# A change to a kernel

A Trainium2 kernel in Tile for eight cores. Each change is traced through the code before it is run; then its result is given, and at the end why.

## The inputs

From the reference program:

~~~python
kernel_name = 'mk_flamingo_gated_d1_seqx_r8_b3f39c'
~~~

The reference program's inputs, by name, type and shape, before any split over the cores:

~~~text
x: bfloat16 [16, 128, 256]
ctx_2048: bfloat16 [16, 128, 256]
g_xattn: bfloat16 [1]
g_ffn: bfloat16 [1]
L0_xattn_ssm_kernel: bfloat16 [16, 256]
L0_xattn_D: bfloat16 [16]
L0_ffn_w_router: bfloat16 [256, 32]
L0_ffn_corr_bias: bfloat16 [32]
L0_ffn_gate_w: bfloat16 [32, 256, 176]
L0_ffn_up_w: bfloat16 [32, 256, 176]
L0_ffn_down_w: bfloat16 [32, 176, 256]
L0_ffn_sh_gate_w: bfloat16 [256, 352]
L0_ffn_sh_up_w: bfloat16 [256, 352]
L0_ffn_sh_down_w: bfloat16 [352, 256]
~~~

## The kernel

This version passes the check below. Lines that stand in the diff are not repeated here, as marked.

~~~python
import numpy as np
import concourse.bass as bass
from concourse import mybir
from concourse.kernels.custom_comms.operand import get_peer_info
from concourse.libnrt import PhysicalAddress, logical_to_physical_core_id
dt = mybir.dt
ALU = mybir.AluOpType
ACT = mybir.ActivationFunctionType
AX = mybir.AxisListType
ET = mybir.EngineType
F32, F32R, BF16, F16, I32 = dt.float32, dt.float32r, dt.bfloat16, dt.float16, dt.int32
E, M, H = 32, 176, 256
EPS = 1e-5
SKIP = 64
ALLC = ("core_a", "core_b", "hbm")
def input_shard_spec():
    return {
        "x": (None, ALLC, None),
        "ctx_2048": (None, ALLC, None),
        "L0_xattn_ssm_kernel": (ALLC, None),
        "L0_xattn_D": (ALLC,),
    }
# ... lines 23 to 46 stand in the diff
    ):
        kpad = cp.tile([2, 384], BF16, name="kpad")
# ... lines 49 to 79 stand in the diff
        nc.sync.dma_start(out=shg[:], in_=ins["L0_ffn_sh_gate_w"].rearrange("(p k) m -> p k m", k=2))
# ... lines 81 to 215 stand in the diff
        pr = sp.tile([128, 16, 6], F32, name="pr")
        nc.vector.tensor_tensor(pr[:, :, 0:3], s4[:, :, 0:3], s4[:, :, 1:4], ALU.add)
        nc.vector.tensor_tensor(pr[:, :, 3:5], s4[:, :, 0:2], s4[:, :, 2:4], ALU.add)
        nc.vector.tensor_tensor(pr[:, :, 5:6], s4[:, :, 0:1], s4[:, :, 3:4], ALU.add)
        gs = sp.tile([128, 16], F32, name="gs")
        nc.vector.tensor_reduce(gs[:], pr[:], AX.X, ALU.max)
        m8 = sp.tile([128, 2, 8], F32, name="m8")
        for h in range(2):
            nc.vector.max(m8[:, h], gs[:, 8 * h:8 * h + 8])
        low = sp.tile([128, 16], F32, name="low")
        nc.vector.tensor_tensor(low[:].rearrange("p (h g) -> p h g", h=2), gs[:].rearrange("p (h g) -> p h g", h=2), m8[:, :, 3:4].broadcast_to([128, 2, 8]), ALU.is_lt)
        mk = sp.tile([128, 2, E], F32, name="mk")
        nc.vector.scalar_tensor_tensor(mk[:].rearrange("p h (g f) -> p (h g) f", f=4), low[:].unsqueeze(2).broadcast_to([128, 16, 4]), -1e30, s4, ALU.mult, ALU.add)
        m6 = sp.tile([128, 2, 8], F32, name="m6")
        for h in range(2):
# ... lines 231 to 257 stand in the diff
            g_ = wp.tile([128, 2, 2, M], BF16, name=f"gw{c}")
            u_ = wp.tile([128, 2, 2, M], BF16, name=f"uw{c}")
            d_ = wp.tile([128, 3, H], BF16, name=f"dw{c}")
            gw.append(g_); uw.append(u_); dw.append(d_)
            for s in range(2):
                slot = offs[0:1, 2 * c + s:2 * c + s + 1]
                o = nc.values_load(slot, engines=(ET.SP,), skip_runtime_bounds_check_because=why)
                op = nc.values_load(slot, engines=(ET.Pool,), skip_runtime_bounds_check_because=why)
                def ld(eng, dst, src):
                    eng.dma_start(out=dst, in_=src, bounds_check="skip_entire_dma")
                for t_, nm_ in ((g_, "L0_ffn_gate_w"), (u_, "L0_ffn_up_w")):
# ... lines 269 to 345 stand in the diff
                def mask(r):
                    return get_peer_info(peer(r), peer(0)).peer_dma_mask
                r = arm.logical % 8
# ... lines 349 to 359 stand in the diff
~~~

## The check

Each version is built for the chip and then run in the instruction-level simulator with its race detector on. The run must end, and the outputs must be finite and agree with the reference within bounds. A version can fail by a data race, a semaphore race, a deadlock, NaN or inf, wrong values, a read of memory that it has not written, or a refusal by the build. The simulator fills memory that was never written with NaN and refuses most reads of bytes that still belong to an earlier tile. Tile gives a tile its slot at its first write; tiles of one tag take their slots in the order in which the code first writes them, while other ready work may be reordered; a deadlock over slots is found when the kernel is built. The race detector takes semaphore waits and drains, with what follows from them, as order. Queue order serves between TensorE's matmuls and transposes, except in the row-tile case below; on another engine it does not order a compute instruction's write after an earlier compute instruction's read, whatever the distance. It also counts as data races, when nothing orders them, two engines on one PSUM bank and 32-partition quadrant, reads included; two matmuls from different row tiles of one tiling mode into one bank and quadrant; and two Pool instructions in which different Q7 cores both read or both write the same 16 partitions, the cores being counted from each operand's start partition. A wait on an engine's compute instruction covers its earlier compute instructions. Most reads of SBUF or PSUM bytes last written under another tensor's name are refused, padding included.

## Change 1, to the kernel above

~~~diff
--- before.py
+++ after.py
@@ -23,24 +23,29 @@
 def sub(ap, offset, dims):
     return bass.AP(ap.tensor, ap.offset + offset, [list(ap.ap[0])] + [list(d) for d in dims])
 def constants():
+    import ml_dtypes
     eye = np.eye(128, dtype=np.float32)
-    tri = np.triu(np.ones((128, 128), np.float32), 1)
-    iota = np.broadcast_to(np.arange(32, dtype=np.float32), (128, 32))
-    ev = np.broadcast_to(np.arange(128, dtype=np.float32)[:, None], (128, 2))
-    import ml_dtypes
-    return np.concatenate([eye, eye[:, ::-1], tri, iota, ev], axis=1).astype(ml_dtypes.bfloat16)
+    desc = np.broadcast_to(SKIP - np.arange(E, dtype=np.float32), (128, E))
+    col = (SKIP - np.arange(128, dtype=np.float32))[:, None]
+    first = np.concatenate([eye, eye[:, ::-1]], axis=1)
+    second = np.concatenate([desc, np.concatenate([col, col], axis=1)], axis=1)
+    return first.astype(ml_dtypes.bfloat16), second.astype(ml_dtypes.bfloat16)
 def kernel(tc, ins, outs):
+    with tc.manual_schedule():
+        emit(tc, ins, outs)
+def emit(tc, ins, outs):
     nc = tc.nc
     x, ctx = ins["x"], ins["ctx_2048"]
     out = outs[0]
-    cst_np = constants()
-    cst_d = nc.inline_tensor(cst_np, name="consts")
-    gat = nc.dram_tensor("gathered", [16, 128, 256], BF16)
+    c1_np, c2_np = constants()
+    c1_d = nc.inline_tensor(c1_np, name="consts1")
+    c2_d = nc.inline_tensor(c2_np, name="consts2")
+    gats = [nc.dram_tensor(f"gathered{r}", [16, 16, 256], BF16) for r in range(1, 8)]
     with (
         tc.sbuf_pool(name="const", bufs=1) as cp,
         tc.sbuf_pool(name="wts", bufs=1) as wp,
         tc.sbuf_pool(name="work", bufs=1) as sp,
-        tc.sbuf_pool(name="ring", bufs=3) as rp,
+        tc.sbuf_pool(name="ring", bufs=4) as rp,
         tc.psum_pool(name="big", bufs=4) as pg,
         tc.psum_pool(name="small", bufs=2) as pt,
         tc.psum_pool(name="accs", bufs=1) as pa,
@@ -49,31 +54,31 @@
         nc.vector.memset(kpad[:], 0.0)
         warm = cp.tile([128, 512], BF16, name="warm")
         nc.vector.memset(warm[:], 0.0)
+        epsc = cp.tile([128, 1], F32, name="epsc")
+        nc.vector.memset(epsc[:], EPS)
+        c1 = cp.tile([128, 256], BF16, name="c1")
+        c2 = cp.tile([128, E + 2], BF16, name="c2")
         xs = sp.tile([128, 2, 256], BF16, name="xs")
+        xr = sp.tile([128, 2, 256], BF16, name="xr")
         cs = sp.tile([128, 2, 256], BF16, name="cs")
-        cst = cp.tile([128, cst_np.shape[1]], BF16, name="cst")
-        nc.sync.dma_start(out=cs[:, 0], in_=ctx[:, 0:8, :])
-        nc.scalar.dma_start(out=cst[:], in_=cst_d[:, :])
+        nc.scalar.dma_start(out=c1[:], in_=c1_d[:, :])
+        nc.sync.dma_start(out=cs[:], in_=ctx.rearrange("b (g r) l -> (b g) r l", r=2))
         nc.sync.dma_start(out=kpad[:, 127:383], in_=ins["L0_xattn_ssm_kernel"][:, :])
-        nc.scalar.dma_start(out=xs[:, 0], in_=x[:, 0:8, :])
-        nc.sync.dma_start(out=cs[:, 1], in_=ctx[:, 8:16, :])
-        nc.scalar.dma_start(out=xs[:, 1], in_=x[:, 8:16, :])
+        nc.sync.dma_start(out=xs[:], in_=x.rearrange("b (g r) l -> (b g) r l", r=2))
         dsk = cp.tile([128, 2], BF16, name="dsk")
         nc.gpsimd.dma_start(out=dsk[:], in_=ins["L0_xattn_D"][:].partition_broadcast(128))
         gx = cp.tile([128, 2], BF16, name="gx")
         nc.gpsimd.dma_start(out=gx[:, 0:1], in_=ins["g_xattn"][:].partition_broadcast(128))
         nc.gpsimd.dma_start(out=gx[:, 1:2], in_=ins["g_ffn"][:].partition_broadcast(128))
-        bias = cp.tile([128, E], BF16, name="bias")
-        nc.gpsimd.dma_start(out=bias[:], in_=ins["L0_ffn_corr_bias"][:].partition_broadcast(128))
-        wr = cp.tile([128, 2, E], BF16, name="wr")
-        nc.gpsimd.dma_start(out=wr[:], in_=ins["L0_ffn_w_router"].rearrange("(p k) e -> p k e", k=2))
-        idb, flip, tri = cst[:, 0:128], cst[:, 128:256], cst[:, 256:384]
-        iota, ev = cst[:, 384:416], cst[:, 416:417]
+        idb, flip = c1[:, 0:128], c1[:, 128:256]
+        desc, col = c2[:, 0:E], c2[:, E:E + 1]
         hank = cp.tile([128, 2, 256], BF16, name="hank")
         toep = cp.tile([128, 2, 256], F32R, name="toep")
         for h in range(2):
             src = kpad[h:h + 1, :]
             nc.sync.dma_start(out=hank[:, h], in_=bass.AP(src.tensor, src.offset, [list(src.ap[0]), [1, 128], [1, 256]]))
+        for h in range(2):
+            nc.sync.dma_start(out=xr[:, h], in_=x[:, 8 * h:8 * h + 8, :])
         shg = wp.tile([128, 2, 352], BF16, name="shg")
         shu = wp.tile([128, 2, 352], BF16, name="shu")
         shd = wp.tile([128, 3, H], BF16, name="shd")
@@ -81,135 +86,198 @@
         nc.sync.dma_start(out=shu[:], in_=ins["L0_ffn_sh_up_w"].rearrange("(p k) m -> p k m", k=2))
         for b, (o, w) in enumerate(((0, 112), (112, 128), (240, 112))):
             nc.sync.dma_start(out=shd[0:w, b], in_=ins["L0_ffn_sh_down_w"][o:o + w])
-        epsc = cp.tile([128, 1], F32, name="epsc")
-        nc.vector.memset(epsc[:], EPS)
+        def warmup(n):
+            for _ in range(n):
+                w_ = pg.tile([128, 512], F32, name="gu")
+                nc.tensor.matmul(w_[:], warm[:, 0:128], warm[:], start=True, stop=True)
         dum = cp.tile([128, 1], F32, name="dum")
-        nc.scalar.activation(dum[:], epsc[:], ACT.Silu)
+        nc.scalar.activation(dum[:], epsc[:], ACT.Sqrt)
+        warmup(7)
+        kt = sp.tile([128, 2, 256], BF16, name="kt")
+        qt = sp.tile([128, 2, 256], F32, name="qt")
+        def transposed(dst, src, dtype, ident):
+            tp = pt.tile([128, 2, 2, 128], dtype, name="tp")
+            for c in range(2):
+                for r in range(2):
+                    nc.tensor.transpose(tp[:, c, r], src[:, r, 128 * c:128 * c + 128], ident)
+            for c in range(2):
+                nc.scalar.copy(dst[:, c].rearrange("s (p r) -> s r p", r=2), tp[:, c])
+        transposed(kt, cs, BF16, idb)
+        warmup(3)
+        mv = sp.tile([128, 2, 2], F32, name="mv")
+        for r in range(2):
+            st = sp.tile([128, 6], F32, name=f"st{r}")
+            nc.vector.bn_stats(st[:], xs[:, r])
+            nc.vector.bn_aggr(mv[:, r], st[:])
+        sd = sp.tile([128, 2], F32, name="sd")
+        nc.scalar.activation(sd[:].unsqueeze(2), mv[:, :, 1:2], ACT.Sqrt, bias=epsc[:])
+        rs = sp.tile([128, 2], F32, name="rs")
+        nc.vector.reciprocal(rs[:], sd[:])
+        nm = sp.tile([128, 2], F32, name="nm")
+        nc.vector.scalar_tensor_tensor(nm[:].unsqueeze(2), mv[:, :, 0:1], -1.0, rs[:].unsqueeze(2), ALU.mult, ALU.mult)
         idf = cp.tile([128, 128], F32, name="idf")
         nc.gpsimd.tensor_copy(idf[:], idb)
+        kvs = [[sp.tile([128, 1024], F32R, name=f"kv{h}{c}") for c in range(2)] for h in range(2)]
+        def head_cols(t, c, h):
+            return t[:, c].rearrange("s (b h i) -> s b h i", h=2, i=8)[:, :, h]
+        def make_kv(eng, h, c):
+            k3 = head_cols(kt, c, h)
+            eng.tensor_tensor(
+                kvs[h][c][:].rearrange("p (i b j) -> p i b j", i=8, j=8),
+                k3.rearrange("p b i -> p i b").unsqueeze(3).broadcast_to([128, 8, 16, 8]),
+                k3.unsqueeze(1).broadcast_to([128, 8, 16, 8]),
+                ALU.mult,
+            )
+        make_kv(nc.vector, 0, 0)
+        make_kv(nc.gpsimd, 0, 1)
+        q = sp.tile([128, 2, 256], F32, name="q")
+        for r in range(2):
+            nc.scalar.activation(q[:, r], xs[:, r], ACT.Identity, bias=nm[:, r:r + 1], scale=rs[:, r:r + 1])
+        def make_toep(h):
+            tt = pt.tile([128, 256], F32, name="tp")
+            nc.tensor.matmul(tt[:], flip, hank[:, h], start=True, stop=True)
+            nc.vector.scalar_tensor_tensor(toep[:, h, 0:128], idb, dsk[:, h:h + 1], tt[:, 0:128], ALU.mult, ALU.add)
+            nc.scalar.copy(toep[:, h, 128:256], tt[:, 128:256])
+        make_toep(0)
+        warmup(2)
+        transposed(qt, q, F32, idf[:])
+        ys, ps = {}, {}
+        def conv(h, t):
+            for n in range(2):
+                sl = slice(512 * n, 512 * n + 512)
+                y = pg.tile([128, 512], F32, name="gu")
+                for s in range(t + 1):
+                    o = 128 * (t - s)
+                    nc.tensor.matmul(y[:], toep[:, h, o:o + 128], kvs[h][s][:, sl], start=(s == 0), stop=(s == t))
+                ys[h, t, n] = y
+        def times_q(h, t, n, via_pool=False):
+            if (h, t) not in ps:
+                ps[h, t] = sp.tile([128, 1024], F32R, name=f"p{h}{t}")
+            y, p = ys[h, t, n], ps[h, t]
+            q3 = head_cols(qt, t, h).rearrange("p b i -> p i b")[:, 4 * n:4 * n + 4]
+            eng = nc.vector
+            if via_pool:
+                yc = sp.tile([128, 512], F32, name=f"yc{h}{t}{n}")
+                nc.scalar.copy(yc[:], y[:])
+                y, eng = yc, nc.gpsimd
+            eng.tensor_tensor(
+                p[:, 512 * n:512 * n + 512].rearrange("p (i b j) -> p i b j", i=4, j=8),
+                y[:].rearrange("p (i b j) -> p i b j", i=4, j=8),
+                q3.unsqueeze(3).broadcast_to([128, 4, 16, 8]),
+                ALU.mult,
+            )
+        x1p = [pa.tile([128, 256], F32, name=f"x1p{h}") for h in range(2)]
+        def sum_heads(h, t, n):
+            for i in range(4 * n, 4 * n + 4):
+                nc.tensor.matmul(x1p[h][:, 128 * t:128 * t + 128], ps[h, t][:, 128 * i:128 * i + 128], idr[:], start=False, stop=(i == 7 and t == 1))
+        def residual(h):
+            nc.tensor.matmul(x1p[h][:], idb, xr[:, h], start=True, stop=False)
+        conv(0, 0)
+        times_q(0, 0, 0)
+        times_q(0, 0, 1)
+        make_toep(1)
+        make_kv(nc.vector, 1, 0)
+        conv(0, 1)
+        tg = cp.tile([128, 2], F32, name="tg")
+        nc.scalar.activation(tg[:], gx[:], ACT.Tanh)
         idr = cp.tile([128, 128], F32R, name="idr")
-        nc.gpsimd.tensor_copy(idr[:], idb)
+        nc.gpsimd.tensor_scalar(idr[:], idb, tg[:, 0:1], None, ALU.mult)
+        nc.scalar.activation(dum[:], epsc[:], ACT.Sqrt)
+        make_kv(nc.gpsimd, 1, 1)
+        times_q(0, 1, 0)
+        times_q(0, 1, 1)
+        residual(0)
+        sum_heads(0, 0, 0)
+        sum_heads(0, 0, 1)
+        conv(1, 0)
+        sum_heads(0, 1, 0)
+        sum_heads(0, 1, 1)
+        bias = cp.tile([128, E], BF16, name="bias")
+        wr = cp.tile([128, 2, E], BF16, name="wr")
+        nc.gpsimd.dma_start(out=wr[:], in_=ins["L0_ffn_w_router"].rearrange("(p k) e -> p k e", k=2))
+        nc.gpsimd.dma_start(out=bias[:], in_=ins["L0_ffn_corr_bias"][:].partition_broadcast(128))
+        nc.gpsimd.dma_start(out=c2[:], in_=c2_d[:, :])
+        times_q(1, 0, 0)
+        times_q(1, 0, 1, via_pool=True)
         idh = cp.tile([128, 128], F16, name="idh")
         nc.gpsimd.tensor_copy(idh[:], idb)
-        neg = cp.tile([128, 1], BF16, name="neg")
-        nc.gpsimd.memset(neg[:], -float(SKIP))
-        one = cp.tile([128, 1], BF16, name="one")
-        nc.gpsimd.memset(one[:], 1.0)
+        onem = cp.tile([128, 128], BF16, name="onem")
+        nc.gpsimd.memset(onem[:], 1.0)
         comb = sp.tile([128, 2, 128], BF16, name="comb")
         nc.gpsimd.memset(comb[:], 0.0)
         bias2 = cp.tile([128, E], F32, name="bias2")
         nc.gpsimd.tensor_scalar(bias2[:], bias[:], 2.0, None, ALU.mult)
-        tg = cp.tile([128, 2], F32, name="tg")
+        colf = cp.tile([128, 1], F32, name="colf")
+        nc.gpsimd.tensor_copy(colf[:], col)
+        conv(1, 1)
         x1s = sp.tile([128, 2, 256], F32, name="x1s")
         xn = sp.tile([128, 2, 256], F16, name="xn")
-        kts, qts = [], []
-        for h in range(2):
-            kt = sp.tile([128, 2, 128], BF16, name=f"kt{h}")
-            tp = pt.tile([128, 256], BF16, name="tp")
-            for c in range(2):
-                nc.tensor.transpose(tp[:, 128 * c:128 * c + 128], cs[:, h, 128 * c:128 * c + 128], idb)
-            nc.scalar.copy(kt[:].rearrange("p c f -> p (c f)"), tp[:])
-            kts.append(kt)
-        mv = sp.tile([128, 2, 2], F32, name="mv")
-        for h in range(2):
-            st = sp.tile([128, 6], F32, name=f"st{h}")
-            nc.vector.bn_stats(st[:], xs[:, h])
-            nc.vector.bn_aggr(mv[:, h], st[:])
-        ve = sp.tile([128, 2], F32, name="ve")
-        nc.vector.tensor_scalar(ve[:].unsqueeze(2), mv[:, :, 1:2], EPS, None, ALU.add)
-        gi = sp.tile([128, 2], I32, name="gi")
-        nc.vector.tensor_scalar(gi[:], ve[:].bitcast(I32), 1, None, ALU.logical_shift_right)
-        rs = sp.tile([128, 2], F32, name="rs")
-        nc.vector.tensor_scalar(rs[:].bitcast(I32), gi[:], -1, 0x5F3759DF, ALU.mult, ALU.add)
-        nt = sp.tile([128, 2], F32, name="nt")
-        for _ in range(3):
-            nc.gpsimd.tensor_tensor(nt[:], rs[:], rs[:], ALU.mult)
-            nc.gpsimd.tensor_tensor(nt[:], nt[:], ve[:], ALU.mult)
-            nc.gpsimd.tensor_scalar(nt[:], nt[:], -0.5, 1.5, ALU.mult, ALU.add)
-            nc.gpsimd.tensor_tensor(rs[:], rs[:], nt[:], ALU.mult)
-        nm = sp.tile([128, 2], F32, name="nm")
-        nc.gpsimd.tensor_tensor(nm[:].unsqueeze(2), mv[:, :, 0:1], rs[:].unsqueeze(2), ALU.mult)
-        nc.gpsimd.tensor_scalar(nm[:], nm[:], -1.0, None, ALU.mult)
-        kvs = []
-        for h in range(2):
-            kv = []
-            for c in range(2):
-                v = sp.tile([128, 1024], F32R, name=f"kv{h}{c}")
-                k3 = kts[h][:, c].rearrange("p (b i) -> p b i", i=8)
-                (nc.gpsimd if (h, c) == (1, 1) else nc.vector).tensor_tensor(
-                    v[:].rearrange("p (i b j) -> p i b j", i=8, j=8),
-                    k3.rearrange("p b i -> p i b").unsqueeze(3).broadcast_to([128, 8, 16, 8]),
-                    k3.unsqueeze(1).broadcast_to([128, 8, 16, 8]),
-                    ALU.mult,
-                )
-                kv.append(v)
-            kvs.append(kv)
-        for h in range(2):
-            tt = pt.tile([128, 256], F32, name="tp")
-            nc.tensor.matmul(tt[:], flip, hank[:, h], start=True, stop=True)
-            nc.vector.scalar_tensor_tensor(toep[:, h, 0:128], idb, dsk[:, h:h + 1], tt[:, 0:128], ALU.mult, ALU.add)
-            nc.scalar.copy(toep[:, h, 128:256], tt[:, 128:256])
-        for h in range(2):
-            q = sp.tile([128, 256], F32, name=f"q{h}")
-            nc.scalar.activation(q[:], xs[:, h], ACT.Identity, bias=nm[:, h:h + 1], scale=rs[:, h:h + 1])
-            qt = sp.tile([128, 2, 128], F32, name=f"qt{h}")
-            tp = pt.tile([128, 256], F32, name="tp")
-            for c in range(2):
-                nc.tensor.transpose(tp[:, 128 * c:128 * c + 128], q[:, 128 * c:128 * c + 128], idf[:])
-            nc.scalar.copy(qt[:].rearrange("p c f -> p (c f)"), tp[:])
-            qts.append(qt)
-        nc.scalar.activation(tg[:], gx[:], ACT.Tanh)
-        nc.scalar.activation(dum[:], tg[:, 0:1], ACT.Square)
-        nc.scalar.activation(dum[:], dum[:], ACT.Sqrt)
+        xnt = sp.tile([128, 2, 256], F16, name="xnt")
         sd2 = sp.tile([128, 2], F32, name="sd2")
         rs2 = sp.tile([128, 2], F32, name="rs2")
-        for h in range(2):
-            kv = kvs[h]
-            x1p = pa.tile([128, 256], F32, name=f"x1p{h}")
-            for t in range(2):
-                p = rp.tile([128, 1024], F32R, name="p")
-                for n in range(2):
-                    sl = slice(512 * n, 512 * n + 512)
-                    y = pg.tile([128, 512], F32, name="gu")
-                    for s in range(t + 1):
-                        o = 128 * (t - s)
-                        nc.tensor.matmul(y[:], toep[:, h, o:o + 128], kv[s][:, sl], start=(s == 0), stop=(s == t))
-                    q3 = qts[h][:, t].rearrange("p (b i) -> p i b", i=8)[:, 4 * n:4 * n + 4]
-                    nc.vector.tensor_tensor(
-                        p[:, sl].rearrange("p (i b j) -> p i b j", i=4, j=8),
-                        y[:].rearrange("p (i b j) -> p i b j", i=4, j=8),
-                        q3.unsqueeze(3).broadcast_to([128, 4, 16, 8]),
-                        ALU.mult,
-                    )
-                for i in range(8):
-                    lhs = p[:, 128 * i:128 * i + 128]
-                    nc.tensor.matmul(x1p[:, 128 * t:128 * t + 128], lhs, idr[:], start=(i == 0), stop=(i == 7))
-            nc.vector.scalar_tensor_tensor(x1s[:, h], x1p[:], tg[:, 0:1], xs[:, h], ALU.mult, ALU.add)
+        mv2 = [sp.tile([128, 2], F32, name=f"mv2{h}") for h in range(2)]
+        def norm_stats(h):
             st = sp.tile([128, 6], F32, name=f"st2{h}")
-            nc.vector.bn_stats(st[:], x1s[:, h])
-            mv2 = sp.tile([128, 2], F32, name=f"mv2{h}")
-            nc.vector.bn_aggr(mv2[:], st[:])
-            nc.scalar.activation(sd2[:, h:h + 1], mv2[:, 1:2], ACT.Sqrt, bias=epsc[:])
+            nc.vector.bn_stats(st[:], x1p[h][:])
+            nc.vector.bn_aggr(mv2[h][:], st[:])
+            nc.scalar.activation(sd2[:, h:h + 1], mv2[h][:, 1:2], ACT.Sqrt, bias=epsc[:])
+        def norm_apply(h):
             nc.vector.reciprocal(rs2[:, h:h + 1], sd2[:, h:h + 1])
-            nc.vector.tensor_scalar(xn[:, h], x1s[:, h], mv2[:, 0:1], rs2[:, h:h + 1], ALU.subtract, ALU.mult)
-        nc.scalar.activation(dum[:], sd2[:, 1:2], ACT.Silu)
-        xnt = sp.tile([128, 2, 256], F16, name="xnt")
-        combT = sp.tile([128, 256], BF16, name="combT")
-        sel = sp.tile([128, 32], BF16, name="sel")
-        offs = sp.tile([1, 33], I32, name="offs")
-        for h in range(2):
+            nc.vector.tensor_scalar(xn[:, h], x1p[h][:], mv2[h][:, 0:1], rs2[:, h:h + 1], ALU.subtract, ALU.mult)
+        def norm_transpose(h):
             tp = pt.tile([128, 2, 128], F16, name="tp")
             for k in range(2):
                 nc.tensor.transpose(tp[:, k], sub(xn[:], h * 256 + k, [[2, 128]]), idh[:])
-            (nc.scalar.copy if h == 0 else nc.vector.tensor_copy)(xnt[:, :, 128 * h:128 * h + 128], tp[:])
+            return tp
         lg = pt.tile([128, 2, E], F32, name="tp")
-        for h in range(2):
+        def logits(h):
             for k in range(2):
                 nc.tensor.matmul(lg[:, h], xnt[:, k, 128 * h:128 * h + 128], wr[:, k], start=(k == 0), stop=(k == 1))
+        times_q(1, 1, 0)
+        norm_stats(0)
+        times_q(1, 1, 1)
+        residual(1)
+        sum_heads(1, 0, 0)
+        sum_heads(1, 1, 0)
+        sum_heads(1, 0, 1)
+        norm_apply(0)
+        sum_heads(1, 1, 1)
+        tp0 = norm_transpose(0)
+        nc.scalar.copy(xnt[:, :, 0:128], tp0[:])
+        logits(0)
+        norm_stats(1)
+        nc.scalar.activation(dum[:], sd2[:, 1:2], ACT.Silu)
+        norm_apply(1)
+        tp1 = norm_transpose(1)
+        nc.vector.tensor_copy(xnt[:, :, 128:256], tp1[:])
+        logits(1)
         th = sp.tile([128, 2, E], F32, name="th")
         nc.scalar.activation(th[:], lg[:], ACT.Tanh, scale=0.5)
         sc = sp.tile([128, 2, E], F32, name="sc")
         nc.gpsimd.tensor_scalar(sc[:], th[:], 0.5, 0.5, ALU.mult, ALU.add)
+        for h in range(2):
+            nc.scalar.copy(x1s[:, h], x1p[h][:])
+        acc = [pa.tile([128, 256], F32, name=f"x1p{h}") for h in range(2)]
+        def gate_up(w, lhs):
+            gu = pg.tile([128, 512], F32, name="gu")
+            for f, g in ((0, 0), (256, 1)):
+                for k in range(2):
+                    nc.tensor.matmul(gu[0:w, f:f + 256], lhs(g, k), xnt[:, k], start=(k == 0), stop=(k == 1))
+            sil = rp.tile([128, 256], BF16, name="sil")
+            nc.scalar.activation(sil[0:w], gu[0:w, 0:256], ACT.Silu)
+            return gu, sil
+        def down_mm(a, w, rows, first, last):
+            for h in range(2):
+                nc.tensor.matmul(acc[h][:], a[0:w, 128 * h:128 * h + 128], rows, start=first, stop=last)
+        pending = []
+        for b, (o, w) in enumerate(((0, 112), (112, 128), (240, 112))):
+            gu, sil = gate_up(w, lambda g, k: (shg, shu)[g][:, k, o:o + w])
+            up = rp.tile([128, 256], BF16, name="up")
+            nc.scalar.copy(up[0:w], gu[0:w, 256:512])
+            a = sp.tile([128, 256], BF16, name=f"sha{b}")
+            nc.gpsimd.tensor_tensor(a[0:w], up[0:w], sil[0:w], ALU.mult)
+            pending.append((a, w, shd[0:w, b]))
+        closing = pending.pop()
         sfc = sp.tile([128, 2, E], F32, name="sfc")
         nc.vector.tensor_tensor(sfc[:], th[:], bias2[:].unsqueeze(1).broadcast_to([128, 2, E]), ALU.add)
         s4 = sfc[:].rearrange("p h (g f) -> p (h g) f", f=4)
@@ -231,27 +299,41 @@
             nc.vector.max(m6[:, h], mk[:, h])
         for h in range(2):
             nc.vector.scalar_tensor_tensor(comb[:, h, 0:E], mk[:, h], m6[:, h, 5:6], sc[:, h], ALU.is_ge, ALU.mult)
-        oc = pt.tile([128, 40], F32, name="tp")
-        for h in range(2):
-            nc.tensor.matmul(oc[:, 0:1], comb[:, h], one[:], start=(h == 0), stop=(h == 1))
-        act = sp.tile([128, 1], BF16, name="act")
-        nc.vector.tensor_scalar(act[:], oc[:, 0:1], 0.0, None, ALU.is_gt)
-        actf = sp.tile([128, 1], F32, name="actf")
-        nc.vector.tensor_scalar(actf[:], oc[:, 0:1], 0.0, None, ALU.is_gt)
-        ps = pt.tile([128, 1], F32, name="tp")
-        nc.tensor.matmul(ps[:], tri, act[:], start=True, stop=True)
-        pos = sp.tile([128, 1], F32, name="pos")
-        nc.vector.tensor_copy(pos[:], ps[:])
-        nc.vector.tensor_scalar(sel[:], iota, pos[:], actf[:], ALU.is_equal, ALU.mult)
-        ob = pt.tile([128, 40], F32, name="tp")
-        nc.tensor.matmul(ob[:, 0:32], ev.broadcast_to([128, 128]), sel[:], start=True, stop=False)
-        nc.tensor.matmul(ob[:, 0:32], neg[:].broadcast_to([128, 128]), sub(sel[:], 0, [[2, 16], [0, 2]]), start=False, stop=True)
-        nc.tensor.matmul(ob[:, 32:33], one[:].broadcast_to([128, 128]), act[:], start=True, stop=True)
-        nc.vector.tensor_scalar(offs[:], ob[0:1, 0:33], float(SKIP), None, ALU.add)
-        tp = pt.tile([128, 2, 128], BF16, name="tp")
-        for h in range(2):
-            nc.tensor.transpose(tp[:, h], comb[:, h], idb)
-        nc.scalar.copy(combT[:].rearrange("p (h t) -> p h t", h=2), tp[:])
+        oc = pt.tile([128, E], F32, name="tp")
+        for h in range(2):
+            nc.tensor.matmul(oc[:], onem[:], comb[:, h, 0:E], start=(h == 0), stop=(h == 1))
+        combT = sp.tile([128, 256], BF16, name="combT")
+        tpc = pt.tile([128, 2, 128], BF16, name="tp")
+        for h in range(2):
+            nc.tensor.transpose(tpc[:, h], comb[:, h], idb)
+        nc.scalar.copy(combT[:].rearrange("p (h t) -> p h t", h=2), tpc[:])
+        key = sp.tile([128, 4, E], F32, name="key")
+        val = sp.tile([128, E], F32, name="val")
+        sel = sp.tile([128, E], BF16, name="sel")
+        offs = sp.tile([1, E], I32, name="offs")
+        fill = sp.tile([1, E], F32, name="fill")
+        cnt = sp.tile([1, E], F32, name="cnt")
+        num = sp.tile([1, 1], F32, name="num")
+        numi = sp.tile([1, 1], I32, name="numi")
+        nc.vector.scalar_tensor_tensor(key[:, 0], oc[:], 0.0, desc, ALU.is_gt, ALU.mult)
+        for r in range(4):
+            sl = slice(8 * r, 8 * r + 8)
+            v = val[:, sl]
+            nc.vector.max(v, key[:, r])
+            v2 = val[0:1, sl].rearrange("p (c s) -> p s c", s=2)
+            f2 = fill[:, sl].rearrange("p (c s) -> p s c", s=2)
+            o2 = offs[:, sl].rearrange("p (c s) -> p s c", s=2)
+            nc.vector.tensor_scalar(o2[:, 0], v2[:, 0], -1.0, float(SKIP), ALU.mult, ALU.add)
+            nc.vector.scalar_tensor_tensor(f2[:, 1], v2[:, 1], 0.0, v2[:, 0], ALU.is_equal, ALU.mult)
+            nc.vector.tensor_tensor(f2[:, 0], f2[:, 1], v2[:, 1], ALU.add)
+            nc.vector.tensor_scalar(o2[:, 1], f2[:, 0], -1.0, float(SKIP), ALU.mult, ALU.add)
+            nc.vector.tensor_scalar(sel[:, sl], v, colf[:], None, ALU.is_equal)
+            if r == 0:
+                nc.vector.tensor_scalar(cnt[:], key[0:1, 0], 0.0, None, ALU.is_gt)
+                nc.vector.tensor_reduce(num[:], cnt[:], AX.X, ALU.add)
+                nc.vector.tensor_copy(numi[:], num[:])
+            if r < 3:
+                nc.vector.match_replace(key[:, r + 1], v, key[:, r], 0.0)
         why = "slots past the last used pair hold an index out of bounds on purpose: their load is skipped"
         gw, uw, dw = [], [], []
         for c in range(16):
@@ -269,77 +351,76 @@
                     ld(nc.sync, t_[:, s].rearrange("p k m -> p (k m)"), ins[nm_][bass.ds(o, 1)].rearrange("e (p k) m -> (e p) (k m)", k=2))
                 rows = lambda v: ins["L0_ffn_down_w"][bass.ds(v, 1)].rearrange("e m h -> (e m) h")
                 if s == 0:
-                    ld(nc.sync, d_[0:112, 0], rows(o)[0:112])
+                    if c % 2:
+                        ld(nc.sync, d_[0:112, 0], rows(o)[0:112])
+                    else:
+                        ld(nc.gpsimd, d_[0:112, 0], rows(op)[0:112])
                     ld(nc.gpsimd, d_[0:64, 1], rows(op)[112:176])
                 else:
                     ld(nc.gpsimd, d_[64:128, 1], rows(op)[0:64])
                     ld(nc.gpsimd, d_[0:112, 2], rows(op)[64:176])
-        nexp = nc.values_load(offs[0:1, 32:33], engines=(ET.PE, ET.Activation, ET.DVE), min_val=SKIP, max_val=SKIP + E)
-        acc = [pa.tile([128, 256], F32, name=f"x1p{h}") for h in range(2)]
-        def block(w, lhs, mults):
-            gu = pg.tile([128, 512], F32, name="gu")
-            for f, g in ((0, 0), (256, 1)):
-                for k in range(2):
-                    nc.tensor.matmul(gu[0:w, f:f + 256], lhs(g, k), xnt[:, k], start=(k == 0), stop=(k == 1))
-            sil = rp.tile([128, 256], BF16, name="sil")
-            nc.scalar.activation(sil[0:w], gu[0:w, 0:256], ACT.Silu)
-            a = rp.tile([128, 256], BF16, name="a")
-            nc.vector.tensor_tensor(a[0:w], gu[0:w, 256:512], sil[0:w], ALU.mult)
-            if mults:
-                a2 = rp.tile([128, 256], BF16, name="a2")
-                for lo, hi, m in mults:
-                    nc.vector.tensor_tensor(a2[lo:hi], a[lo:hi], m[lo:hi], ALU.mult)
-                a = a2
-            return a
-        def down_mm(a, w, rows, first, last):
-            for h in range(2):
-                nc.tensor.matmul(acc[h][:], a[0:w, 128 * h:128 * h + 128], rows, start=first, stop=last)
-        def routed(c):
-            gm = rp.tile([128, 2, 2, 64], BF16, name="gm")
-            um = rp.tile([128, 2, 2, 64], BF16, name="um")
-            for dst, src in ((gm, gw[c]), (um, uw[c])):
-                nc.scalar.copy(dst[:], sub(src[:], 112, [[176, 2], [240, 2], [1, 64]]))
+        def combine_rows(c):
             cbp = pt.tile([128, 2, 256], F32, name="tp")
-            cbs = rp.tile([128, 2, 256], BF16, name="cbs")
             for s in range(2):
                 g = 2 * c + s
                 nc.tensor.matmul(cbp[:, s], sel[:, g:g + 1].broadcast_to([128, 128]), combT[:], start=True, stop=True)
+            cbs = rp.tile([128, 2, 256], BF16, name="cbs")
             nc.scalar.copy(cbs[:], cbp[:])
-            raw, mid = (gw[c], uw[c]), (gm, um)
+            return cbs
+        started = [False]
+        def flush(queue, keep):
+            while len(queue) > keep:
+                a, w, rows = queue.pop(0)
+                down_mm(a, w, rows, not started[0], False)
+                started[0] = True
+        def routed(c, queue, cbs, more):
+            raw = (gw[c], uw[c])
+            mid = [rp.tile([128, 2, 2, 64], BF16, name=f"mid{g}") for g in range(2)]
+            nxt = None
             for b, (w, lhs, mults) in enumerate((
-                (112, lambda g, k: raw[g][:, 0, k, 0:112], ((0, 112, cbs[:, 0]),)),
-                (112, lambda g, k: raw[g][:, 1, k, 64:176], ((0, 112, cbs[:, 1]),)),
-                (128, lambda g, k: mid[g][:, k].rearrange("p s m -> p (s m)"), ((0, 64, cbs[:, 0]), (64, 128, cbs[:, 1]))),
+                (112, lambda g, k: raw[g][:, 0, k, 0:112], ((0, 112, 0),)),
+                (112, lambda g, k: raw[g][:, 1, k, 64:176], ((0, 112, 1),)),
+                (128, lambda g, k: mid[g][:, k].rearrange("p s m -> p (s m)"), ((0, 64, 0), (64, 128, 1))),
             )):
-                a = block(w, lhs, mults)
-                down_mm(a, w, dw[c][0:w, (0, 2, 1)[b]], False, False)
-        hold = sp.tile([128, 256], BF16, name="hold")
-        for b, (o, w) in enumerate(((0, 112), (112, 128), (240, 112))):
-            a = block(w, lambda g, k: (shg, shu)[g][:, k, o:o + w], None)
-            if b < 2:
-                down_mm(a, w, shd[0:w, b], b == 0, False)
-            else:
-                nc.vector.tensor_copy(hold[0:w], a[0:w])
-        for c in range(6):
-            routed(c)
-        def rest(groups):
-            if groups:
-                with tc.If(nexp > SKIP + 2 * groups[0][0]):
-                    for c in groups[0]:
-                        routed(c)
-                    rest(groups[1:])
-        rest([[6], [7], [8], [9], [10, 11], [12, 13, 14, 15]])
-        down_mm(hold, 112, shd[0:112, 2], False, True)
+                gu, sil = gate_up(w, lhs)
+                a = rp.tile([128, 256], BF16, name="a")
+                nc.vector.tensor_tensor(a[0:w], gu[0:w, 256:512], sil[0:w], ALU.mult)
+                a2 = rp.tile([128, 256], BF16, name="a2")
+                for lo, hi, s in mults:
+                    nc.vector.tensor_tensor(a2[lo:hi], a[lo:hi], cbs[lo:hi, s], ALU.mult)
+                if b == 0:
+                    for g in range(2):
+                        nc.scalar.copy(mid[g][:], sub(raw[g][:], 112, [[176, 2], [240, 2], [1, 64]]))
+                flush(queue, 1)
+                queue.append((a2, w, dw[c][0:w, (0, 2, 1)[b]]))
+                if b == 1 and more:
+                    nxt = combine_rows(c + 1)
+            return nxt
+        cbs = combine_rows(0)
+        sure = 6
+        for c in range(sure):
+            cbs = routed(c, pending, cbs, c + 1 < sure)
+        nexp = nc.values_load(numi[0:1, 0:1], engines=(ET.PE, ET.Activation, ET.DVE), min_val=0, max_val=E)
+        def rest(groups, queue):
+            if not groups:
+                flush(queue, 0)
+                return
+            with tc.If(nexp > 2 * groups[0][0]) as cmp:
+                mine = list(queue)
+                cb = combine_rows(groups[0][0])
+                for c in groups[0]:
+                    cb = routed(c, mine, cb, c != groups[0][-1])
+                rest(groups[1:], mine)
+            with cmp.Else():
+                flush(list(queue), 0)
+        rest([[6], [7], [8], [9], [10, 11], [12, 13, 14, 15]], pending)
+        down_mm(*closing, False, True)
         fin = [sp.tile([128, 256], BF16, name=f"fin{h}") for h in range(2)]
         for h in range(2):
             nc.vector.scalar_tensor_tensor(fin[h][:], acc[h][:], tg[:, 1:2], x1s[:, h], ALU.mult, ALU.add)
-        for _ in range(16):
-            w_ = pg.tile([128, 512], F32, name="gu")
-            nc.tensor.matmul(w_[:], warm[:, 0:128], warm[:], start=True, stop=True)
-        gap = gat[:, :, :]
-        with tc.collective(replica_groups=[list(range(8))], shared_outs=[gap], sems=1) as cc:
-            (recv,) = cc.sems
-            for arm in tc.SwitchCoreId([ET.Pool, ET.SP], n=128):
+        gaps = [g[:, :, :] for g in gats]
+        with tc.collective(replica_groups=[list(range(8))], shared_outs=gaps, sems=7) as cc:
+            for arm in tc.SwitchCoreId([ET.Pool, ET.SP, ET.Activation], n=128):
                 chip = arm.logical - arm.logical % 8
                 def peer(r):
                     return PhysicalAddress.from_phys(logical_to_physical_core_id(chip + r))
@@ -349,11 +430,11 @@
                 if r:
                     to = peer(0)
                     for h in range(2):
-                        row = 16 * r + 8 * h
-                        cc.remote_dma(gap[:, row:row + 8, :], fin[h][:], remote_sem=recv, pid=to.pnc, routing_id=to.rid, dma_engine_mask=mask(r))
+                        cc.remote_dma(gaps[r - 1][:, 8 * h:8 * h + 8, :], fin[h][:], remote_sem=cc.sems[r - 1], pid=to.pnc, routing_id=to.rid, dma_engine_mask=mask(r))
                 else:
                     for h in range(2):
                         nc.sync.dma_start(out=out[:, 8 * h:8 * h + 8, :], in_=fin[h][:])
                     cc.wait_entry_barrier(synchronizes=[])
-                    cc.wait_inc(recv, sum(2 * mask(k).bit_count() for k in range(1, 8)), acquire=[gap])
-                    nc.sync.dma_start(out=out[:, 16:128, :], in_=gap[:, 16:128, :])
+                    for k in range(1, 8):
+                        cc.wait_inc(cc.sems[k - 1], 2 * mask(k).bit_count(), acquire=[gaps[k - 1]])
+                        (nc.scalar if k % 2 else nc.sync).dma_start(out=out[:, 16 * k:16 * k + 16, :], in_=gaps[k - 1])
~~~

### Trace

1. Hunks in order.
   - Constants split into `c1` [128,256] and `c2` [128,34]. `manual_schedule` wraps the body. `gat` becomes seven DRAM tensors. Ring bufs go 3 to 4.
   - `xs`/`cs` get a row-pair layout and `xr` is new.
   - The rsqrt iteration becomes Sqrt plus reciprocal. `kt`/`qt` are built by `transposed`. Conv, times_q, sum_heads and residual are reordered. `idr` carries `tg`.
   - Shared experts move ahead of the top-k selection. Selection uses `max`/`match_replace`.
   - Some down loads move to Pool. Routed blocks keep a queue of pending down matmuls, across If/Else.
   - The collective uses 7 semaphores.

2. Layout. `x.rearrange("b (g r) l -> (b g) r l", r=2)` puts row 2g+r of batch b at partition 8b+g, slot r. `transposed` writes column 2p+r = 16b+2g+r = 16b+row. `head_cols` splits this as (b, h, i), giving 16b+8h+i. For b=0, row 9: p=4, r=1, column 9, h=1, i=1. For b=15, row 15: column 255. Both are right. Statistics are per (p, r), and `q[:, r]` uses `nm[:, r]` and `rs[:, r]`, so the indices agree. `xr[:, h]` keeps partition 8b+i, which matches the (b j) rows of the head sums.

3. Does `x1p` hold the right sum? `residual(h)` starts all 256 columns with `start=True`, and every `sum_heads` uses `start=False`. The start clears the whole bank's bits (the Trainium skill, PSUM page), and its own write then sets bits in all columns, so every later matmul adds. For h=1 the order is (0,0), (1,0), (0,1), (1,1), eight blocks for each t, with the stop at the last. The stop flag has no effect on the bits. `idr = idb * tg` gives x + tg*y. The old code added the same two terms on DVE. Values agree, up to F32R rounding of tg.

4. PSUM slots: 4 `gu` + 2 `tp` + 2 `x1p` = 8 banks. The F32 `tp` [128,2,2,128] is exactly 2048 bytes. In code order `tp` goes kt, toep0, qt, toep1, tp0, lg, tp1, oc, tpc, cbp. `lg` is first written in `logits(0)`, after tp0's copy, so tp1 takes tp0's slot while lg stays live. `th` reads lg before oc needs a slot. `gu`: conv(0,0) has two, read before conv(0,1). conv(1,0) follows times_q(0,1,*). conv(1,1) follows times_q(1,0,*). At most four are live. The second `x1p` pair waits for `nc.scalar.copy(x1s[:, h], x1p[h][:])`, issued before the first flush. No cycle here.

5. Does `lg` lose data when h=1 starts? `start` clears bits only, and h=0 is finished by then. The same holds for the two halves of `gu`.

6. Operands. Pool's compute instructions read only SBUF: `yc`, `kt`, `qt`, `th`, `up`, `sil`, `idb`, `tg`, `bias`, `col`. `times_q` via Pool first copies y with ScalarE. DVE instructions take at most one tensor from PSUM: `tt` with idb, `oc` with desc, `gu` with sil, `acc` with x1s. Pool's compute operands all start at partition 0, so no two Q7 cores mix.

7. Selection. `oc` with `onem` broadcasts the column sums. Key is 64-e for used experts, from 64 down to 33, else 0. Round 0 takes the eight largest, `match_replace` zeros them, and round 3 ends at slot 31. Offsets: an even slot gives 64-v = e. An odd slot with v1=0 gets 64-v0, so a valid row. Both zero gives 64, which is skipped. Suspicion: `sel` for v=0 matches `colf` = 0 at partition 64. `combT` row 64 is column 64 of comb, which `memset(comb, 0.0)` zeroed, so the combine row is 0. Integers up to 64 are exact in bf16. `numi` counts key>0, and `nexp > 2*group` equals the old test without SKIP.

8. Shared queue. `pending` holds sha0 and sha1, with sha2 as `closing`. In routed(0), b=0, `flush(queue, 1)` issues sha0 with start=True on both acc banks. After that start=False, and closing has stop=True. On b=1 sha1 goes, on b=2 the block (0,0). After each routed call two `a2` entries remain.

9. Down matmuls across If. After c=5 the queue holds c5b1 and c5b2. The If body flushes them through `mine`, and the Else flushes them through `list(queue)`. Each runtime path issues each entry once: with nexp false at 6, Else issues two; in the true path c6b0 and c6b1 issue one each. Inner Else branches flush their own two. The sums are complete on every path.

10. Slots of those `a2` tiles. Tag `a2` has 4 slots. Inside the body c6b0 and c6b1 take two free ones, and c6b2 needs the slot of c5b1. That tile's matmul is already issued in the same body, but it has another accessor in the Else, written later. If a release waits for every accessor in text order, c6b2 never gets a slot and the build reports a deadlock. At runtime the branches are exclusive, so the reuse is sound. No printed line shows which way the builder treats a tile used in both arms. This stays open as the main risk. `cbs`, `mid`, `sil` and `a` are local to one arm, so they raise no such question.

11. Weights. `gw`/`uw`/`dw` of pairs 0 to 5 are read unconditionally, as `routed(0..5)` was before. The even-c load through Pool uses `op`, loaded from the same slot. d_ rows 0:112, 0:64, 64:128 and 0:112 are written for s=0 and s=1, and blocks read widths 112, 112, 128. Covered.

12. First reads. `epsc` is memset before `dum`, and `kpad` is memset and then loaded. `comb` 32:128 is memset. `up`, `sil` and `a` are read only on 0:w. `wr`, `bias` and `c2` are loaded before `bias2`, `colf` and the logits.

13. Collective. Sender r writes `gaps[r-1]` in two halves and signals `cc.sems[r-1]`. Core 0 waits for 2*bit_count of that mask, the full count of both DMAs, so no partial count passes. Each semaphore has one sender. `acquire=[gaps[k-1]]` ties the wait to the later read, on ScalarE for odd k and on SP for even k. Activation is in the switch's engine list. Output rows 16k to 16k+16 are disjoint, and k=1 and k=7 cover 16:32 and 112:128.

14. Weighing. Arithmetic, PSUM bits, layouts and semaphore counts close. The riskiest new access is the `a2` reuse of step 10. A build deadlock would come first if it exists, but nothing printed makes it certain. The value side closes by the zero columns of `comb` and the per-sender waits. The forecast is a pass, with the slot deadlock as the chief alternative.

Verdict before the run: it passes the check (chance of passing: 62 in 100).

### Result

The version deadlocked.

~~~text
concourse.bass_interp.DeadlockException: Deadlock detected!
Tile a2_1199 (needed by I-1182, BassTileConditionalBlock from kernel.py::408) is waiting for a slot of tag 'a2' (without tag= or offset=, a tile's tag is its name) of pool 'ring' (bufs=4); all of that tag's slots are held by a2_1102, a2_1115, a2_1164, a2_1177.
If the tiles on a line above must be live at the same time, raise bufs= for their tag or give some of them another tag.
Core 0, ins I-2441, BassTileRelease from test.py::544 deadlocked waiting for instruction I-1203, InstMatmult from kernel.py::271 to complete in instruction I-2441
Core 0, ins I-2441, BassTileRelease from test.py::544 deadlocked waiting for instruction I-1649, InstMatmult from kernel.py::271 to complete in instruction I-2441
Core 0 deadlocked waiting for tile slot a2_1199 (space=SB, bytes=65536, tag=Some("a2_ring_106")) in instruction I-1182
~~~

## Trying a fix

Step 10 found this: tag `a2` of pool `ring` (bufs=4). By the counts, a2_1102/a2_1115 and a2_1164/a2_1177 are queued pairs of two levels, and a2_1199 is pair 7's first. Release I-2441 awaits I-1203 and I-1649, likely in opposite arms. Carried tiles need slots outside the ring.

~~~diff
--- before.py
+++ after.py
@@ -386,5 +386,6 @@
                 a = rp.tile([128, 256], BF16, name="a")
                 nc.vector.tensor_tensor(a[0:w], gu[0:w, 256:512], sil[0:w], ALU.mult)
-                a2 = rp.tile([128, 256], BF16, name="a2")
+                carried = b > 0 and not more
+                a2 = (sp if carried else rp).tile([128, 256], BF16, name=f"carry{c}_{b}" if carried else "a2")
                 for lo, hi, s in mults:
                     nc.vector.tensor_tensor(a2[lo:hi], a[lo:hi], cbs[lo:hi, s], ALU.mult)
~~~

Only the last two blocks of a group's last pair cross an If, and there `more` is false. Their fourteen tiles get names of their own, so no later tile waits for their releases; the remaining `a2` tiles retire within their body. The cost is 7 KiB per partition, and the printed tiles leave ample room. The risk left is another fault behind the deadlock, in selection, the PSUM order or the collective; the trace found none. Chance of passing: 77 in 100.

The patched version passed the check.

The run confirms that the deadlock over `a2` slots is gone and that no second fault hid behind it; the patched version was not run on a chip. The patch cures the fault for the check and adds no wait. It gives up 7 KiB per partition and keeps the queue across every If. Twelve of the fourteen named tiles cross an If: pair 15's two are flushed by `rest([])` and could have stayed in the ring.

## Why change 1 failed

The rule that decides the case: a tile's slot comes free only when the readers in every arm are done, and the Else readers are placed after the whole body, nested Ifs included. The message shows it in one release that waits for two `down_mm` matmuls. `flush(queue, 1)` followed by an append leaves two entries at each If, and `mine = list(queue)` beside `flush(list(queue), 0)` gives both of them readers in both arms. Before the change `routed` called `down_mm` straight after `block`, so every reader of an `a2` tile stood in the arm that wrote it.

On a chip. The build stops while the instructions are being ordered, so no program exists and nothing reaches a chip.

The trace in hindsight. Step 10 found the right tag, pool size and question, then left it open: "No printed line shows which way the builder treats a tile used in both arms." Step 14 then forecast a pass. It took the deadlock for the less likely outcome, although readers printed in two arms must all be counted before a slot can be given away.

Step 10 also put the shortage at the wrong place. It had c6b2 waiting for c5b1's slot. But c6b0's `down_mm` does not depend on c6b2, so that slot can come free. The message's block fits a shortage one level deeper, at the first block of pair 7. Step 9 followed the queue for the sums alone: it noted that the inner Else branches flush their own two, but did not add up the tiles still held at each level. Carrying it into `rest(groups[1:], mine)` shows two more held tiles at each level against four slots: two at the first If, four at the second. That count needs only the printed `flush(queue, 1)`, `mine = list(queue)`, `flush(list(queue), 0)` and `bufs=4`.

To carry over. When a change carries tiles from a rotating tag into If blocks, nested or not, and reads them in both arms, treat each such tile as held until both arms are placed. Add the live tiles over all nesting levels, and the next tile to be written, before asking whether the values are right: a sum above the tag's `bufs` deadlocks the build.
